# Second layer: context rows loaded early into a buffer shared with the first layer, attention scores alternating between two PSUM banks, and norm groups and scratch rearranged

A Trainium2 kernel in raw Bass, reviewed for correctness before it was run.

## The reference

~~~python
import numpy as np
import jax
import jax.numpy as jnp
def _softmax(x, axis=-1):
    return jax.nn.softmax(x, axis=axis)
def _gelu(x):
    return jax.nn.gelu(x, approximate=True)
def _silu(x):
    return jax.nn.silu(x)
def _sigmoid(x):
    return jax.nn.sigmoid(x)
def _layernorm(x, axis=-1, eps=1e-05):
    m = jnp.mean(x, axis=axis, keepdims=True)
    v = jnp.var(x, axis=axis, keepdims=True)
    return (x - m) / jnp.sqrt(v + eps)
def _scatter_add(tgt, idx, src, axis=0):
    return tgt.at[idx].add(src)
def _segment_sum(src, seg, n):
    return jax.ops.segment_sum(src, seg, n)
kernel_name = 'mk_xattn_ffn_d2_seqx_r4_5a370c'
def setup_inputs(seed: int=0):
    np.random.seed(seed)
    _w = jnp.asarray
    def _rec_inputs():
        import jax
        import jax.numpy as jnp
        _rk = jax.random.key(seed)
        x = -0.0003929 + 0.9999 * jax.random.normal(jax.random.fold_in(_rk, 1), (32, 128, 256), jnp.float32)
        _lenS = 128 - jax.random.randint(jax.random.fold_in(_rk, 7), (32,), 0, max(1, 128 // 4) + 1, jnp.int32)
        _lenS2 = 128 - jax.random.randint(jax.random.fold_in(_rk, 8), (32,), 0, max(1, 128 // 4) + 1, jnp.int32)
        _ctx_1024P = jax.random.normal(jax.random.fold_in(_rk, 11), (32, 16, 256), jnp.float32)
        _ctx_1024c = jax.random.dirichlet(jax.random.fold_in(_rk, 511), 0.3 * jnp.ones((16,), jnp.float32), (32, 128))
        _ctx_1024t = jnp.einsum('bsk,bkd->bsd', _ctx_1024c, _ctx_1024P)
        _ctx_1024t = _ctx_1024t * jax.lax.rsqrt(jnp.mean(jnp.square(_ctx_1024t)) + 1e-12) * 0.953939
        ctx_1024 = 2.81802e-05 + 1.00001 * (_ctx_1024t + 0.3 * jax.random.normal(jax.random.fold_in(_rk, 611), (32, 128, 256), jnp.float32))
        _validS = jnp.arange(128)[None, :] < _lenS[:, None]
        _validS2 = jnp.arange(128)[None, :] < _lenS2[:, None]
        _causal = jnp.tril(jnp.ones((128, 128), dtype=bool))
        mask_BxS_bk1 = jnp.broadcast_to(_validS[:, :], (32, 128))
        return (x, ctx_1024, mask_BxS_bk1)
    x, ctx_1024, mask_BxS_bk1 = _rec_inputs()
    def _L0_xattn_setup():
        import jax, jax.numpy as jnp
        import numpy as np
        B, L, D = (4, 1024, 256)
        key = jax.random.key(seed)
        k1, k2 = jax.random.split(key)
        Q = jax.random.normal(k1, (B, L, D), dtype=jnp.float32)
        K = jax.random.normal(k2, (B, L, D), dtype=jnp.float32)
        return {'Q': Q, 'K': K}
    _L0_xattn_all = _L0_xattn_setup()
    _L0_xattn_in = {k: v for k, v in _L0_xattn_all.items() if k in ()}
    del _L0_xattn_all
    def _L0_ffn_setup():
        import jax, jax.numpy as jnp
        import numpy as np
        TOP_K = 2
        key = jax.random.key(seed)
        k1, k2, k3, k4 = jax.random.split(key, 4)
        B, T, D, H, E = (2, 512, 256, 512, 8)
        x = jax.random.normal(k1, (B, T, D), dtype=jnp.float32)
        w12 = jax.random.normal(k2, (E, 2 * H, D), dtype=jnp.float32) * D ** (-0.5)
        w3 = jax.random.normal(k3, (E, D, H), dtype=jnp.float32) * H ** (-0.5)
        gate_w = jax.random.normal(k4, (E, D), dtype=jnp.float32) * D ** (-0.5)
        return {'x': x, 'w12': w12, 'w3': w3, 'gate_w': gate_w}
    _L0_ffn_all = _L0_ffn_setup()
    _L0_ffn_in = {k: v for k, v in _L0_ffn_all.items() if k in ('w12', 'w3', 'gate_w')}
    del _L0_ffn_all
    def _L1_xattn_setup():
        import jax, jax.numpy as jnp
        import numpy as np
        B, S, D = (16, 512, 256)
        NEG_BIG = 1000000000.0
        key0 = jax.random.key(seed)
        kq, kk, kv, km = jax.random.split(key0, 4)
        query = jax.random.normal(kq, (B, S, D), dtype=jnp.float32)
        key = jax.random.normal(kk, (B, S, D), dtype=jnp.float32)
        value = jax.random.normal(kv, (B, S, D), dtype=jnp.float32)
        mask = jax.random.randint(km, (B, S), 0, 2).astype(jnp.bool_)
        return {'query': query, 'key': key, 'value': value, 'mask': mask}
    _L1_xattn_all = _L1_xattn_setup()
    _L1_xattn_in = {k: v for k, v in _L1_xattn_all.items() if k in ()}
    del _L1_xattn_all
    def _L1_ffn_setup():
        import jax, jax.numpy as jnp
        import numpy as np
        EPS = 1e-05
        def rmsnorm(x):
            var = jnp.mean(jnp.square(x), axis=-1, keepdims=True)
            return x * jax.lax.rsqrt(var + 1e-06)
        def activation_quant(x):
            scale = 127.0 / jnp.clip(jnp.max(jnp.abs(x), axis=-1, keepdims=True), EPS, None)
            return jnp.clip(jnp.round(x * scale), -128, 127) / scale
        def weight_quant(w):
            scale = 1.0 / jnp.clip(jnp.mean(jnp.abs(w)), EPS, None)
            return jnp.clip(jnp.round(w * scale), -1, 1) / scale
        def bitlinear(x, w, b):
            xn = rmsnorm(x)
            xq = xn + jax.lax.stop_gradient(activation_quant(xn) - xn)
            wq = w + jax.lax.stop_gradient(weight_quant(w) - w)
            return jnp.einsum('bsi,oi->bso', xq, wq) + b
        key = jax.random.key(seed)
        k1, k2, k3 = jax.random.split(key, 3)
        B, S, D, H = (4, 512, 256, 1024)
        x = jax.random.normal(k1, (B, S, D), dtype=jnp.float32)
        w1 = jax.random.normal(k2, (H, D), dtype=jnp.float32) * D ** (-0.5)
        b1 = jnp.zeros((H,), dtype=jnp.float32)
        w2 = jax.random.normal(k3, (D, H), dtype=jnp.float32) * H ** (-0.5)
        b2 = jnp.zeros((D,), dtype=jnp.float32)
        return {'x': x, 'w1': w1, 'b1': b1, 'w2': w2, 'b2': b2}
    _L1_ffn_all = _L1_ffn_setup()
    _L1_ffn_in = {k: v for k, v in _L1_ffn_all.items() if k in ('w1', 'b1', 'w2', 'b2')}
    del _L1_ffn_all
    return {'x': x, 'ctx_1024': ctx_1024, 'mask_BxS_bk1': mask_BxS_bk1, 'L0_ffn_w12': _L0_ffn_in['w12'], 'L0_ffn_w3': _L0_ffn_in['w3'], 'L0_ffn_gate_w': _L0_ffn_in['gate_w'], 'L1_ffn_w1': _L1_ffn_in['w1'], 'L1_ffn_b1': _L1_ffn_in['b1'], 'L1_ffn_w2': _L1_ffn_in['w2'], 'L1_ffn_b2': _L1_ffn_in['b2']}
def reference(x, ctx_1024, mask_BxS_bk1, L0_ffn_w12, L0_ffn_w3, L0_ffn_gate_w, L1_ffn_w1, L1_ffn_b1, L1_ffn_w2, L1_ffn_b2):
    import jax
    import jax.numpy as jnp
    def _L0_xattn_ref(Q, K):
        import jax, jax.numpy as jnp
        import numpy as np
        B, L, D = (4, 1024, 256)
        scores = jnp.einsum('btd,bsd->bts', K, K)
        Lq = Q.shape[1]
        mask = jnp.tril(jnp.ones((Lq, Lq), dtype=scores.dtype))
        scores = scores * mask[None, :, :]
        Q_proj = jnp.einsum('bts,bsd->btd', scores, Q)
        return Q + Q_proj
    def _L0_ffn_ref(x, w12, w3, gate_w):
        import jax, jax.numpy as jnp
        import numpy as np
        TOP_K = 2
        E = gate_w.shape[0]
        H = w3.shape[-1]
        scores = jnp.einsum('btd,ed->bte', x, gate_w)
        topk_scores, topk_idx = jax.lax.top_k(scores, TOP_K)
        topk_probs = jax.nn.softmax(topk_scores, axis=-1)
        total_probs = jnp.sum(jax.nn.one_hot(topk_idx, E, dtype=topk_probs.dtype) * topk_probs[..., None], axis=-2)
        h12 = jnp.einsum('btd,ehd->bteh', x, w12)
        h1, h2 = (h12[..., :H], h12[..., H:])
        hidden = jax.nn.silu(h1) * h2
        expert_out = jnp.einsum('bteh,edh->bted', hidden, w3)
        y = jnp.sum(total_probs[..., None] * expert_out, axis=-2)
        return y
    def _L1_xattn_ref(query, key, value, mask):
        import jax, jax.numpy as jnp
        import numpy as np
        B, S, D = (16, 512, 256)
        NEG_BIG = 1000000000.0
        d = query.shape[-1]
        scale = 1.0 / jnp.sqrt(jnp.asarray(d, dtype=query.dtype))
        e = jnp.einsum('bid,bjd->bij', query, key) * scale
        m = mask.astype(query.dtype)[:, :, None]
        e = e - (1.0 - m) * NEG_BIG
        a = jax.nn.softmax(e, axis=-1)
        return jnp.einsum('bij,bjd->bid', a, value)
    def _L1_ffn_ref(x, w1, b1, w2, b2):
        import jax, jax.numpy as jnp
        import numpy as np
        EPS = 1e-05
        def rmsnorm(x):
            var = jnp.mean(jnp.square(x), axis=-1, keepdims=True)
            return x * jax.lax.rsqrt(var + 1e-06)
        def activation_quant(x):
            scale = 127.0 / jnp.clip(jnp.max(jnp.abs(x), axis=-1, keepdims=True), EPS, None)
            return jnp.clip(jnp.round(x * scale), -128, 127) / scale
        def weight_quant(w):
            scale = 1.0 / jnp.clip(jnp.mean(jnp.abs(w)), EPS, None)
            return jnp.clip(jnp.round(w * scale), -1, 1) / scale
        def bitlinear(x, w, b):
            xn = rmsnorm(x)
            xq = xn + jax.lax.stop_gradient(activation_quant(xn) - xn)
            wq = w + jax.lax.stop_gradient(weight_quant(w) - w)
            return jnp.einsum('bsi,oi->bso', xq, wq) + b
        h = bitlinear(x, w1, b1)
        h = jax.nn.gelu(h, approximate=False)
        return bitlinear(h, w2, b2)
    x = x + _L0_xattn_ref(_layernorm(x, axis=-1), ctx_1024)
    x = x + _L0_ffn_ref(_layernorm(x, axis=-1), L0_ffn_w12, L0_ffn_w3, L0_ffn_gate_w)
    x = x + _L1_xattn_ref(_layernorm(x, axis=-1), ctx_1024, ctx_1024, mask_BxS_bk1)
    x = x + _L1_ffn_ref(_layernorm(x, axis=-1), L1_ffn_w1, L1_ffn_b1, L1_ffn_w2, L1_ffn_b2)
    return x
_drawn_inputs = setup_inputs
def setup_inputs(seed=0):
    import zlib
    import numpy as np
    out = dict(_drawn_inputs(seed))
    spreads = {'L1_ffn_b1': (0.0, 2.0), 'L1_ffn_b2': (0.0, 2.0)}
    factors = {'L0_ffn_w12': 8.0,
     'L0_ffn_w3': 8.0,
     'L0_ffn_gate_w': 8.0,
     'L1_ffn_w1': 64.0,
     'L1_ffn_w2': 64.0}
    for name, (base, spread) in spreads.items():
        noise = np.random.default_rng([zlib.crc32(name.encode()), seed]).standard_normal(out[name].shape)
        drawn = base * np.exp(spread * noise) if base else spread * noise
        out[name] = jnp.asarray(drawn.astype(out[name].dtype))
    for name, factor in factors.items():
        out[name] = (out[name] * factor).astype(out[name].dtype)
    return out
~~~

## The kernel before

This version passed the check below.

Parts that the change does not touch are left out, as marked.

~~~python
from contextlib import ExitStack
import concourse.bass as bass
from concourse import mybir
ALU = mybir.AluOpType
ACT = mybir.ActivationFunctionType
DT = mybir.dt
F32, F32R, F16, BF16 = DT.float32, DT.float32r, DT.float16, DT.bfloat16
I32, U32, U8 = DT.int32, DT.uint32, DT.uint8
AX_X = mybir.AxisListType.X
P = 128
T = 32
D = 256
DC = D // P
E = 8
H = 512
HC = H // P
F = 1024
FC = F // P
Q = 4
NQ = T // Q
R = 2 * Q
NR = T // R
NB = 2 * T + E - 1
REGION = T * P + P
SPARE = E * REGION
Z_ROWS = SPARE + (E - 1) * P
ZP = 14
ZW = 2 * D + 8
PAD = NB * P
TOKENS = PAD + 2 * T * P
PRE = 2
WEIGH = 7
ZB = 4
READ = 8
LN_EPS = 1e-5
RMS_EPS = 1e-6
QUANT_EPS = 1e-5
NEG_BIG = 1e9
Z_SCALE = 1024.0
ROUND = 1.5 * 2.0 ** 23
LOW_MID = 0x4600
ROUND_LOW = ROUND + LOW_MID
LOW_STEP = 256.0
LOW_OFFSET = 6.0
RSQRT_SEED = 0x5F3759DF
HUGE = 3e38
# ... lines 47 to 86 left out
RSQRT_N = 11
# ... lines 88 to 100 left out
MOMENTS_N = 7
NORM_N = MOMENTS_N + 1 + RSQRT_N
# ... lines 103 to 107 left out
def build(nc, x, c_rows, c_turned, mask, w12, w3, gate, w1, b1, w2, b2, out):
    z_rows = nc.dram_tensor("z_rows", (Z_ROWS, ZW // 2), I32, kind="Internal").ap()
    token_rows = nc.dram_tensor("rows_of_tokens", (TOKENS, D), F32, kind="Internal").ap()
    b1_rows = nc.dram_tensor("b1_part_rows", (2, F), F32, kind="Internal").ap()
    whole = ExitStack()
    with whole:
        def sbw(name, shape, dt):
            return whole.enter_context(nc.sbuf_tensor(name, shape, dt))
        def sem(name):
            return whole.enter_context(nc.semaphore(name))
        PS = whole.enter_context(nc.psum_tensor("banks", [P, 8, 512], F32))
        X1 = sbw("x_rows", [P, T, D], F32)
        ident = sbw("ident", [P, P], F32)
        ident16 = sbw("ident16", [P, P], F16)
        rowmask = sbw("rowmask", [P, T], F32)
        moe = ExitStack()
        whole.enter_context(moe)
        def sbm(name, shape, dt):
            return moe.enter_context(nc.sbuf_tensor(name, shape, dt))
        W12 = sbm("w12_parts", [P, E, 2, DC, 2 * H], F16)
        W3H = sbm("w3_high", [P, E, HC, D], F32R)
        W3L = sbm("w3_low", [P, E, HC, D], F32R)
        blk_inv = sbm("blk_inv", [P, NB], F32)
        blk_exp = sbm("blk_exp", [P, NB], I32)
        blk_row = sbm("blk_row", [P, NB], I32)
        w12_raw = sbm("w12_last_in", [P, DC * 2 * H], F32)
        wsc = sbm("w12_scale", [P, E], F32)
        first_layer = layer0(nc, sem, sbm, PS, X1, ident, ident16, rowmask, W12, W3H, W3L, w12_raw, wsc, blk_exp,
                             blk_row, blk_inv, z_rows, token_rows, x, c_turned, gate, mask, w12, w3)
        moe.close()
        second_layer = layer1(nc, sem, PS, X1, ident, ident16, rowmask, token_rows, c_rows, c_turned, b1, b1_rows, b2,
                              w1, w2, out, *first_layer[5:])
        with nc.Block() as block:
            @block.sync
            def _(sp):
                first_layer[0](sp)
                second_layer[0](sp)
            @block.gpsimd
            def _(pool):
                first_layer[1](pool)
# ... lines 148 to 157 left out
            def _(dve):
                first_layer[4](dve)
                second_layer[4](dve)
def raw_w12(W12, w12_raw, e):
    if e == E - 1:
        return w12_raw[:, :]
# ... lines 164 to 166 left out
def layer0(nc, sem, sbm, PS, X1, ident, ident16, rowmask, W12, W3H, W3L, w12_raw, wsc, blk_exp, blk_row,
# ... lines 168 to 180 left out
    with st:
        def sb(name, shape, dt=F32):
            return st.enter_context(nc.sbuf_tensor(name, shape, dt))
# ... lines 184 to 214 left out
        LG = sb("logits", [P, 8, E])
# ... lines 216 to 227 left out
        LAID_OUT = 16 * (NQ + 1)
# ... lines 229 to 244 left out
        SCALE = 9
        SET_UP = 9
        NORM = 17
        PICK, PUT = 14, 7
        TABLES = 18
        TAILS = 16 * (E + 1)
# ... lines 251 to 268 left out
        ROUTES = ((0, 4), (4, 8), (8, 13), (13, 18), (18, 23), (23, 28), (28, 32))
# ... lines 270 to 276 left out
        STEPS = last_z[-1] + 8
# ... lines 278 to 284 left out
        if True:
            def sync0(sp):
                def load_x(g):
                    sp.dma_start(X1[:, Q * g:Q * g + Q, :], xd[:, Q * g:Q * g + Q, :]).then_inc(rows_in[g], 16)
                def load_c(h):
                    after(sp, sc_made, 2 * h - 2)
                    u = h % 2
                    sp.dma_start(cT[:, 2 * u:2 * u + 2, :], ctd[:, 2 * h:2 * h + 2, :]).then_inc(c_in[u], 16)
                def load_w12(e):
                    sp.dma_start(raw12(e), w12[:, e, :]).then_inc(w12_in[e], 16)
                def load_w3(e):
                    sp.dma_start(W3L[:, e, :, :].bitcast(F32), w3[:, e, :, :]).then_inc(w3_in if e else w3_in0, 16)
                sp.dma_start(gT[:, :, :], gate).then_inc(g_in, 16)
                sp.dma_start(mf[:, :], mask).then_inc(m_in, 16)
# ... lines 299 to 311 left out
                for g in range(NQ):
                    sp.wait_ge(x1_made, Q * g + Q)
                    sp.dma_start(by_token[:, 0, Q * g:Q * g + Q, :], X1[:, Q * g:Q * g + Q, :]).then_inc(laid_out, 16)
                sp.wait_ge(zeros_made, 1)
                sp.dma_start(by_token[:, 1, :, :], cT[:, 0:1, :].broadcast_to([P, T, D])).then_inc(laid_out, 16)
# ... lines 317 to 328 left out
            def pool0(pool):
                pool.memset(ones[:, :], 1.0).then_inc(ones_made, 1)
                pool.memset(ident[:, :], 0.0).then_inc(ones_made, 1)
                pool.wait_ge(ones_made, 2)
                pool.affine_select(out=tri[:, :], in_=ones[:, :], compare_op=ALU.is_ge, fill=0.0,
# ... lines 334 to 336 left out
                pool.wait_ge(made, 2)
                pool.tensor_copy(ident16[:, :], ident[:, :]).then_inc(made, 1)
                pool.tensor_copy(ones16[:, :], ones[:, :]).then_inc(made, 1)
                pool.affine_select(out=lower16[:, :], in_=ones[:, :], compare_op=ALU.is_gt, fill=0.0,
                                   base=0, pattern=[[1, P]], channel_multiplier=-1).then_inc(made, 1)
                def iota(ap, pattern, base):
                    pool.iota(ap, pattern, base=base, channel_multiplier=0,
                              allow_small_or_imprecise_dtypes=True).then_inc(made, 1)
                iota(rev_e[:, :], [[-1, E]], E)
                iota(exp_e[:, :], [[1, E + 1]], 0)
# ... lines 347 to 351 left out
                pool.iota(told[:, :, 0], [[P, T]], base=PAD + T * P, channel_multiplier=1,
                          allow_small_or_imprecise_dtypes=True).then_inc(made, 1)
                pool.iota(spill[:, :], [[P, NB]], base=0, channel_multiplier=1,
                          allow_small_or_imprecise_dtypes=True).then_inc(made, 1)
                def scatter(t):
                    pool.wait_ge(put, PUT * (route_of[t] + 1))
# ... lines 358 to 429 left out
            def pe0(pe):
                def scores(t):
                    after(pe, sm_made, t - 1)
                    pe.wait_ge(c_in[t // 2 % 2], 16 * (t // 4) + 16)
                    bank = PS[:, t % 2, 0:P]
                    for c in range(DC):
                        chunk = cT[:, t % Q, c * P:(c + 1) * P]
                        pe.matmul(bank, chunk, chunk, start=(c == 0), stop=False)
                    pe.matmul(bank, ident16[:, :], ident16[:, :], start=False, stop=True).then_inc(sc_made, 1)
                def product(t):
                    after(pe, x1_made, t - 1)
# ... lines 441 to 444 left out
                def turn_z(t):
                    after(pe, zt_kept, t - 1)
                    pe.wait_ge(z_made, t + 1)
                    for c in range(DC):
                        mm = pe.transpose(PS[:, 4 + t % 2, c * P:(c + 1) * P], z[:, t % 2, c * P:(c + 1) * P], ident[:, :])
                    mm.then_inc(zt_made, 1)
                def logits(t):
                    r = route_of[t]
# ... lines 453 to 490 left out
            def dve0(dve):
# ... lines 492 to 682 left out
                dve.wait_ge(m_in, 16)
                v.tensor_scalar(rowmask[:, :], mf[:, :], -NEG_BIG, NEG_BIG, ALU.mult, ALU.add).then_inc(set_up, 1)
                dve.wait_ge(set_up, SET_UP)
                for t in range(Q):
# ... lines 687 to 727 left out
    with st:
        def sb(name, shape, dt=F32):
            return st.enter_context(nc.sbuf_tensor(name, shape, dt))
# ... lines 731 to 743 left out
        MOVED = [32 * len(range(k, T, ZP)) for k in range(ZP)]
# ... lines 745 to 751 left out
        if True:
# ... lines 753 to 768 left out
            def pool1(pool):
# ... lines 770 to 784 left out
                def hand_out(j):
# ... lines 786 to 788 left out
                    pool.indirect_dma_start(token_rows[:, :], bass.IndirectOffsetOnAxis(ap=dest[:, j:j + 1], axis=0),
                                            X1[:, j % T, :], None, compute_op=ALU.add).then_inc(moved_out[j % ZP], 16)
                for e in range(PRE, E):
                    prepare(e)
# ... lines 793 to 798 left out
            def pe1(pe):
# ... lines 800 to 805 left out
                def up(j, u):
                    for half, made in ((0, h1_made), (1, h2_made)):
                        for hc in range(HC):
                            at = half * H + hc * P
                            n = 0
                            for c in range(DC):
                                for zp, wp in ((0, 0), (1, 0), (0, 1)):
# ... lines 813 to 816 left out
                                    n += 1
                        mm.then_inc(made, 1)
                def down(j, u, e):
                    pe.wait_ge(gl_made, j + 1)
                    after(pe, ye_made, j - 1)
                    n = 0
                    for c in range(HC):
                        for gg, w in ((gh, W3L), (gh, W3H), (gl, W3H)):
# ... lines 825 to 828 left out
                            if n == 3 * HC - 2:
                                may_go_up(j + 2)
                    mm.then_inc(yo_made, 1)
                pe.wait_ge(sm_made, T)
                pe.wait_ge(x1_made, T)
# ... lines 834 to 849 left out
            def act1(act):
# ... lines 851 to 860 left out
                def keep_y(j, u):
                    after(act, moved_out[(j - T) % ZP], moved(j - T) if j >= T else 0)
                    act.wait_ge(weighed, WEIGH * (j // READ + 1))
                    act.wait_ge(yo_made, j + 1)
                    a.activation(X1[:, j % T, :], PS[:, 6 + u, 0:D], ACT.Copy, scale=weight[:, j:j + 1]).then_inc(ye_made, 1)
                act.wait_ge(tables, TABLES)
                act.wait_ge(laid_out, LAID_OUT)
# ... lines 868 to 937 left out
            act1(act)
        def tensor(pe):
            pe0(pe)
            pe1(pe)
        def vector(dve):
            dve0(dve)
            dve1(dve)
    return sync, gpsimd, scalar, tensor, vector, w_ready, rows_in
RB = 2 * R
def layer1(nc, sem, PS, X1, ident, ident16, rowmask, token_rows, cd, ctd, b1, b1_rows, b2, w1, w2, od, steps_done, x_in):
    st = ExitStack()
    with st:
        def sb(name, shape, dt=F32):
            return st.enter_context(nc.sbuf_tensor(name, shape, dt))
        w1q = sb("w1_ternary", [P, DC, F], F16)
        w2q = sb("w2_ternary", [P, FC, D], F16)
        wmean = sb("w_means", [P, 2])
        wmore = sb("w_means_by_step", [P, 2])
        magic = sb("magic", [P, 3])
        b3 = sb("b1_parts", [P, F], F32R)
        b2b = sb("b2_rows", [P, D])
        st3 = sb("x3_moments", [P, T, 6])
        low_sel = sb("mid_shares", [P, 2], F16)
        one16 = sb("ones16_ffn", [P, P], F16)
        w2mid = sb("w2_mid_parts", [P, D], F16)
        b1c = sb("b1_in", [P, F // P])
        bhl = sb("b1_high_low", [P, 2, F // P], F32R)
        cs = sb("c1_in", [P, R, D])
        cTs = sb("c1_T_in", [P, R, DC * P])
        ones = sb("ones_ffn", [P, P])
        wst = sb("w_ffn_in", [P, 2, DC * F])
        sums = sb("abs_sums", [P, 2])
        rec = sb("w_scales", [P, 2])
        rows = sb("expert_rows_in", [P, RB, D])
        qT = sb("q_T", [P, 2, D])
        qs = sb("q_neg", [P, R, D])
        ne = sb("neg_scores", [P, Q, P])
        least = sb("neg_max", [P, Q])
        pr = sb("exps", [P, Q, P])
        pT = sb("exps_T", [P, 2, P])
        total = sb("exp_sums", [P, Q])
        inv = sb("exp_invs", [P, Q])
        stt = sb("moments1_in", [P, T, 6])
        var, rst, gap = (sb(n, [P, R]) for n in ("vars1", "rstds1", "mean_gaps1"))
        qsc, qbi = sb("q_scales", [P, T]), sb("q_biases", [P, T])
        b_in, b1_moved = sem("b_in"), sem("b1_moved")
        b3_made = sem("b1_parts")
        c_in = [sem(f"c1_in{k}") for k in range(R)]
        r_in = [sem(f"rows_in{k}") for k in range(R)]
        w_in = [sem("w1_in"), sem("w2_in")]
        w_summed, w_total, scales_made, magic_made, w_round, w_sign = (sem("w_" + n) for n in (
            "summed", "totalled", "scales", "magic", "rounded", "ternary"))
        x2_own, x2_stat, norms_made, q_made = (sem("a1_" + n) for n in ("x2", "x2_stat", "norms", "q"))
        qt_made, qt_kept, sc_made, ne_made, p_made = (sem("a1_" + n) for n in (
            "q_turned", "q_turned_kept", "scores", "neg_scores", "exps"))
        pt_made, pt_kept, inv_made, o_made, x3_made, x3_stat = (sem("a1_" + n) for n in (
            "pt_made", "pt_kept", "inverse", "out", "x3", "x3_stat"))
        LINKS = 16
        NORMS = ((0, Q), (Q, R)) + tuple((t, t + R) for t in range(R, T, R))
        norm_of = [[t0 <= t < t1 for t0, t1 in NORMS].index(True) for t in range(T)]
        taken_at = {s: [t for t in ((R + s, R + Q + s) if s < Q else (R + Q + s,)) if t < T] for s in range(T)}
        summed = list(range(R)) + [t for s in range(T) for t in taken_at[s]]
        sums_done = {t: i + 1 for i, t in enumerate(summed)}
        d = sb("x_centred", [P, R, D])
        xb = sb("x_plus_b2", [P, R, D])
        t1 = sb("x_rounded", [P, Q, D])
        x1T = sb("x_steps_T", [P, 2, DC * P], F16)
        h = sb("hidden_ffn", [P, R, F])
        junk = sb("squares", [P, F], BF16)
        t2 = sb("h_rounded", [P, Q, F])
        hT = sb("h_steps_T", [P, 2, FC * P], F16)
# ... lines 1009 to 1019 left out
        xt_made, xt_kept, h_made, gelu_made, sq_made, am2_made = (sem("f_" + n) for n in (
            "xt_made", "xt_kept", "h_psum", "gelu", "squares", "amax2"))
        links2, t2_made, ht_made, ht_kept, y_made, fin_made = (sem("f_" + n) for n in (
            "links2", "h_rounded", "ht_made", "ht_kept", "y_psum", "final"))
        o_out = [sem(f"out_stored{k}") for k in range(Q)]
        bt_made, bt_kept = sem("f_alpha_turned"), sem("f_alpha_kept")
        NORMED = tuple((t, t + R) for t in range(0, T, R))
        L1, L2 = 7, 5 + RSQRT_N
        LATE = 9
        XT, BT, YS = 7, 6, (5, 0)
        def low_half(a):
            return a.bitcast(F16).rearrange("p (d two) -> p d two", two=2)[:, :, 0]
        def at(i, k):
            return bass.ds(R * i + k, 1)
        def x_row(i, k):
            return X1[:, at(i, k), :].rearrange("p a d -> p (a d)")
        if True:
            def sync(sp):
                sp.wait_ge(steps_done, E + 1)
                by_token = token_rows[PAD:, :].rearrange("(n t p) d -> p n t d", n=2, p=P)
                def load_x(g):
                    sp.dma_start(X1[:, Q * g:Q * g + Q, :], by_token[:, 0, Q * g:Q * g + Q, :]).then_inc(x_in[g], 16)
                def load_rows(t):
                    after(sp, x2_own, sums_done[t - R] if t >= R else 0)
                    sp.dma_start(rows[:, t % RB, :], by_token[:, 1, t, :]).then_inc(r_in[t % R], 16)
                def load(t):
                    after(sp, o_made, t - (R - 1))
                    sp.dma_start(cTs[:, t % R, :], ctd[:, t:t + 1, :]).then_inc(c_in[t % R], 16)
                    sp.dma_start(cs[:, t % R, :], cd[:, t:t + 1, :]).then_inc(c_in[t % R], 16)
                def load_w(n, part):
                    cols = slice(part * 512, (part + 1) * 512)
                    sp.dma_start(wst[:, n, cols], (w1, w2)[n].rearrange("p c w -> p (c w)")[:, cols]).then_inc(w_in[n], 16)
                sp.dma_start(b1c[:, :], b1.rearrange("(p c) -> p c", c=F // P)).then_inc(b1_moved, 16)
                load_x(0)
                for t in range(Q):
                    load_rows(t)
                load(0)
                load_x(1)
# ... lines 1058 to 1069 left out
                sp.wait_ge(b3_made, 2)
                sp.dma_start(b1_rows.rearrange("r (p c) -> p r c", c=F // P), bhl[:, :, :].bitcast(F32)).then_inc(b1_moved, 16)
                sp.dma_start(b2b[:, :], b2.partition_broadcast(P)).then_inc(b_in, 16)
                for t in range(R, T):
                    load(t)
# ... lines 1075 to 1081 left out
                    if t == 2 * R:
                        sp.wait_ge(b1_moved, 32)
                        sp.wait_ge(magic_made, 9)
                        sp.dma_start(b3[0:2, :].bitcast(F32), b1_rows[:, :]).then_inc(b1_moved, 16)
                        sp.dma_start(b3[2:3, :].bitcast(F32), b1_rows[0:1, :]).then_inc(b1_moved, 16)
                for t in range(T):
                    sp.wait_ge(fin_made, t + 1)
                    sp.dma_start(od[:, t, :], fin[:, t % Q, :]).then_inc(o_out[t % Q], 16)
                sp.wait_ge(b_in, 16)
                for k in range(Q):
                    sp.wait_ge(o_out[k], 16 * NQ)
            def gpsimd(pool):
                pool.wait_ge(steps_done, E + 1)
                pool.memset(ones[:, :], 1.0).then_inc(magic_made, 1)
                pool.memset(magic[:, 0:1], ROUND).then_inc(magic_made, 1)
                pool.memset(magic[:, 1:2], -ROUND).then_inc(magic_made, 1)
                pool.memset(one16[:, :], 1.0).then_inc(magic_made, 1)
                for n, value in enumerate((-4.0, -2.0)):
                    pool.memset(low_sel[:, n:n + 1], value).then_inc(magic_made, 1)
                pool.memset(magic[:, 2:3], -LOW_OFFSET).then_inc(magic_made, 1)
                pool.memset(b3[:, :].bitcast(F32), 0.0).then_inc(magic_made, 1)
                pool.memset(ialT[:, :, :].bitcast(F32), 0.0).then_inc(magic_made, 1)
                def centre(t):
                    after(pool, t1_made, t - (R - 1))
                    pool.wait_ge(fnorms, 2 + NORM_N * [t0 <= t < t1 for t0, t1 in NORMED].index(True))
                    pool.tensor_tensor(d[:, t % R, :], X1[:, t, :], fmean[:, t:t + 1].broadcast_to([P, D]), ALU.subtract)\
                        .then_inc(d_made, 1)
# ... lines 1109 to 1114 left out
                def add_b2(t):
                    after(pool, fin_made, t - (R - 1))
                    pool.wait_ge(x3_made, T)
                    pool.wait_ge(b_in, 16)
                    pool.tensor_tensor(xb[:, t % R, :], X1[:, t, :], b2b[:, :], ALU.add).then_inc(xb_made, 1)
                for t in range(R):
                    centre(t)
# ... lines 1122 to 1131 left out
            def scalar(act):
                act.wait_ge(steps_done, E + 1)
                a = nc.scalar
                def make_q(i, k):
# ... lines 1136 to 1140 left out
                def keep_turned(i, k):
                    after(act, sc_made, R * i + (k - 1))
                    act.wait_ge(qt_made, R * i + (k + 1))
                    a.activation(qT[:, k % 2, :], PS[:, k % 2, 0:D], ACT.Copy).then_inc(qt_kept, 1)
                def exps(i, k):
                    after(act, pt_made, R * i + (k - 3))
                    after(act, inv_made, R * i + (k - 3))
                    act.wait_ge(ne_made, R * i + (k + 1))
                    a.activation(pr[:, k % Q, :], ne[:, k % Q, :], ACT.Exp, scale=-1.0,
                                 bias=least[:, k % Q:k % Q + 1], accum_out=total[:, k % Q:k % Q + 1]).then_inc(p_made, 1)
# ... lines 1151 to 1156 left out
                def size_w(n):
                    act.wait_ge(w_in[n], 64)
                    a.activation(wq(n), wst[:, n, :], ACT.Abs, accum_out=sums[:, n:n + 1]).then_inc(w_summed, 1)
                def round_w(n):
                    act.wait_ge(magic_made, 7)
# ... lines 1162 to 1180 left out
                def keep_xt(t):
                    after(act, h_made, t - 1)
                    act.wait_ge(xt_made, t + 1)
                    a.activation(x1T[:, t % 2, :], PS[:, XT, 0:P].bitcast(F16), ACT.Identity, bias=magic[:, 2:3]).then_inc(xt_kept, 1)
                def keep_b(b):
                    act.wait_ge(magic_made, 9)
                    after(act, h_made, Q * (b - 1))
                    act.wait_ge(bt_made, b + 1)
                    a.activation(ialT[0:3, b % 2, :], PS[0:3, BT, :], ACT.Copy).then_inc(bt_kept, 1)
                def gelu(t):
                    after(act, t2_made, t - (R - 1))
# ... lines 1192 to 1217 left out
            def tensor(pe):
                pe.wait_ge(steps_done, E + 1)
                def turn(i, k):
                    after(pe, qt_kept, R * i + (k - 1))
                    pe.wait_ge(q_made, R * i + (k + 1))
                    for c in range(DC):
                        mm = pe.transpose(PS[:, k % 2, c * P:(c + 1) * P], qs[:, k, c * P:(c + 1) * P], ident[:, :])
                    mm.then_inc(qt_made, 1)
                def scores(i, k):
                    after(pe, ne_made, R * i + k)
                    pe.wait_ge(qt_kept, R * i + (k + 1))
                    pe.wait_ge(c_in[k], 32 * i + 32)
                    for c in range(DC):
                        mm = pe.matmul(PS[:, 2, 0:P], qT[:, k % 2, c * P:(c + 1) * P],
                                       cTs[:, k, c * P:(c + 1) * P], start=(c == 0), stop=(c == DC - 1))
                    mm.then_inc(sc_made, 1)
                def turn_p(i, k):
                    after(pe, pt_kept, R * i + k)
                    pe.wait_ge(p_made, R * i + (k + 1))
                    pe.transpose(PS[:, 3, 0:P], pr[:, k % Q, :], ident[:, :]).then_inc(pt_made, 1)
                def product(i, k):
                    after(pe, x3_made, R * i + (k - 1))
                    pe.wait_ge(pt_kept, R * i + (k + 1))
                    pe.matmul(PS[:, 4 + k % 2, 0:D], pT[:, k % 2, :],
                              cs[:, k, :], start=True, stop=True)\
                        .then_inc(o_made, 1)
                def group(i):
                    for k in range(R):
                        at_tile(turn, i, k, 0)
                        at_tile(scores, i, k, 1)
                        at_tile(turn_p, i, k, 2)
                        at_tile(product, i, k, 3)
                        if i == 2 and k in (2, 3):
                            total(k - 2)
                def total(n):
                    pe.wait_ge(magic_made, 7)
                    pe.wait_ge(w_summed, n + 1)
                    pe.matmul(PS[:, 6, n:n + 1], ones[:, :], sums[:, n:n + 1], start=True, stop=True).then_inc(w_total, 1)
                def mid_sums():
                    pe.wait_ge(w_sign, 2)
                    pe.wait_ge(scales_made, 4)
                    for c in range(FC):
                        mm = pe.matmul(PS[0:2, 6, 0:D], low_sel[:, :], w2q[:, c, :], start=(c == 0), stop=(c == FC - 1))
                    mm.then_inc(w_mid, 1)
                for i in range(NR):
                    group(i)
                mid_sums()
                group(NR)
                def turn_x(t):
                    after(pe, xt_kept, t)
                    pe.wait_ge(t1_made, t + 1)
                    for c in range(DC):
                        mm = pe.transpose(PS[:, XT, 0:P].bitcast(F16)[:, c * P:(c + 1) * P],
                                          low_half(t1[:, t % Q, c * P:(c + 1) * P]), ident16[:, :])
                    mm.then_inc(xt_made, 1)
                def turn_b(b):
                    pe.wait_ge(links1, L1 * (b + 1))
                    after(pe, bt_kept, b)
                    for n in range(Q):
                        mm = pe.transpose(PS[0:3, BT, n * P:(n + 1) * P], ial3[:, n, :].bitcast(F32), ident[:, :])
                    mm.then_inc(bt_made, 1)
                def up(t):
                    if t % Q == 0:
# ... lines 1281 to 1287 left out
                    for half in range(2):
                        mm = pe.matmul(PS[:, 1 + half, :], ialT[:, t // Q % 2, (t % Q) * P:(t % Q + 1) * P],
                                       b3[:, half * 512:(half + 1) * 512], start=False, stop=True)
                    mm.then_inc(h_made, 1)
                def turn_h(t):
                    if t == 0:
# ... lines 1294 to 1297 left out
                    for c in range(FC):
                        mm = pe.transpose(PS[:, 3 + t % 2, :].bitcast(F16)[:, c * P:(c + 1) * P],
                                          low_half(t2[:, t % Q, c * P:(c + 1) * P]), ident16[:, :])
                    mm.then_inc(ht_made, 1)
                def down(t):
                    after(pe, fin_made, t - 1)
                    pe.wait_ge(ht_kept, t + 1)
                    bank = PS[:, YS[t % 2], 0:D]
                    pe.matmul(bank, one16[0:2, :], w2mid[0:2, :], start=True, stop=False)
                    for c in range(FC):
                        mm = pe.matmul(bank, hT[:, t % 2, c * P:(c + 1) * P], w2q[:, c, :], start=False, stop=(c == FC - 1))
                    mm.then_inc(y_made, 1)
                pe.wait_ge(w2_mid, 1)
                turn_b(0)
                turn_x(0)
                pe.wait_ge(b1_moved, 64)
                pe.wait_ge(qt_kept, T)
                pe.wait_ge(ne_made, T)
                for s in range(T + LATE):
                    if s + 1 < T:
                        turn_x(s + 1)
                    if s < T:
                        up(s)
                    if s % Q == 1 and s + 3 < T:
                        turn_b(s // Q + 1)
                    if 0 <= s - 7 < T:
                        down(s - 7)
                    if 0 <= s - 5 < T:
                        turn_h(s - 5)
            def vector(dve):
                dve.wait_ge(steps_done, E + 1)
                v = nc.vector
                def sum_own(t):
                    dve.wait_ge(x_in[t // Q], 32)
                    dve.wait_ge(r_in[t % R], 16 * (t // R) + 16)
                    v.tensor_tensor(X1[:, t, :], X1[:, t, :], rows[:, t % RB, :], ALU.add).then_inc(x2_own, 1)
                def moments_x(t):
                    dve.wait_ge(x2_own, sums_done[t])
                    v.bn_stats(stt[:, t, :], X1[:, t, :]).then_inc(x2_stat, 1)
                def norms(b):
                    part = slice(*NORMS[b])
                    dve.wait_ge(x2_stat, part.stop)
                    ch = Chain(dve, norms_made, LINKS * b)
                    s_in = stt[:, part, :]
                    n = part.stop - part.start
                    vr, r, g = (a[:, 0:n] for a in (var, rst, gap))
                    m, u, vs, gs = (PS[:, 7, 256 + R * k:256 + R * k + n] for k in range(4))
                    ch.post(v.tensor_tensor(m, s_in[:, :, 1], s_in[:, :, 4], ALU.add))
                    ch.post(v.tensor_tensor(g, s_in[:, :, 1], s_in[:, :, 4], ALU.subtract))
                    ch.post(v.tensor_tensor(vs, s_in[:, :, 2], s_in[:, :, 5], ALU.add))
                    yield
                    ch.join()
                    ch.post(v.tensor_scalar(vr, vs, 1.0 / D, LN_EPS, ALU.mult, ALU.add))
                    ch.post(v.tensor_tensor(gs, g, g, ALU.mult))
                    yield
                    ch.join()
# ... lines 1354 to 1380 left out
                    ch.post(v.tensor_scalar(qsc[:, part], r, -0.375 / 16.0, None, ALU.mult))
                    yield
                    ch.join()
                    ch.post(v.scalar_tensor_tensor(out=qbi[:, part], in0=m, scalar=-0.5, in1=qsc[:, part],
                                                   op0=ALU.mult, op1=ALU.mult))
                    assert ch.n == LINKS
                def masked(i, k):
                    after(dve, p_made, R * i + (k - 3))
                    dve.wait_ge(sc_made, R * i + (k + 1))
                    v.tensor_scalar(ne[:, k % Q, :], PS[:, 2, 0:P], rowmask[:, at(i, k)], HUGE, ALU.add, ALU.min,
                                    accum_out=least[:, k % Q:k % Q + 1]).then_inc(ne_made, 1)
                def invert(i, k):
                    after(dve, x3_made, R * i + (k - 3))
                    dve.wait_ge(p_made, R * i + (k + 1))
                    v.reciprocal(inv[:, k % Q:k % Q + 1], total[:, k % Q:k % Q + 1]).then_inc(inv_made, 1)
                def add_out(i, k):
                    dve.wait_ge(o_made, R * i + (k + 1))
                    dve.wait_ge(inv_made, R * i + (k + 1))
                    v.scalar_tensor_tensor(out=x_row(i, k), in0=PS[:, 4 + k % 2, 0:D], scalar=inv[:, k % Q:k % Q + 1],
                                           in1=x_row(i, k), op0=ALU.mult, op1=ALU.add).then_inc(x3_made, 1)
                def moments_x3(i, k):
                    apart(dve, x3_made, R * i + (k + 1))
                    v.bn_stats(st3[:, at(i, k), :].rearrange("p a s -> p (a s)"), x_row(i, k)).then_inc(x3_stat, 1)
                def group(i):
                    for k in range(R):
# ... lines 1406 to 1427 left out
                        if s == 22:
                            dve.wait_ge(scales_made, 4)
                            v.tensor_scalar(wmore[:, :], wmean[:, :], LOW_STEP / 127.0, None, ALU.mult).then_inc(scales_made, 1)
                        if T - Q <= s < T + Q:
                            largest_x(s - (T - Q))
                        if T <= s < T + Q:
                            advance(first_x, 2)
                def b1_parts():
                    dve.wait_ge(b1_moved, 16)
                    v.tensor_copy(bhl[:, 0, :], b1c[:, :]).then_inc(b3_made, 1)
                    dve.wait_ge(b3_made, 1)
                    v.tensor_tensor(bhl[:, 1, :], b1c[:, :], bhl[:, 0, :].bitcast(F32), ALU.subtract).then_inc(b3_made, 1)
                def mean_of(n):
                    dve.wait_ge(w_total, n + 1)
                    v.tensor_scalar(wmean[:, n:n + 1], PS[:, 6, n:n + 1], 1.0 / (D * F), QUANT_EPS, ALU.mult, ALU.max)\
                        .then_inc(scales_made, 1)
                    dve.wait_ge(scales_made, 2 * n + 1)
                    v.reciprocal(rec[:, n:n + 1], wmean[:, n:n + 1]).then_inc(scales_made, 1)
                CHAIN_AT = {s: b for b, s0 in enumerate((0, 4, 12, 20)) for s in range(s0, s0 + 3)}
                CHAIN_AT = {s: b + 1 for s, b in CHAIN_AT.items()}
                FFN_AT = {s: n for n, s0 in enumerate((15, 23, 31)) for s in range(s0, s0 + 5)}
                coming = [norms(b) for b in range(len(NORMS))]
                for t0 in (0, Q):
                    for t in range(t0, t0 + Q):
                        sum_own(t)
                    for t in range(t0, t0 + Q):
                        moments_x(t)
                    if t0 == 0:
# ... lines 1456 to 1541 left out
                def finish(t):
                    after(dve, o_out[t % Q], 16 * (t // Q))
                    dve.wait_ge(links2, L2 * (t // Q + 1))
                    dve.wait_ge(xb_made, t + 1)
                    dve.wait_ge(y_made, t + 1)
                    v.scalar_tensor_tensor(out=fin[:, t % Q, :], in0=PS[:, YS[t % 2], 0:D], scalar=be[:, t % R:t % R + 1],
                                           in1=xb[:, t % R, :], op0=ALU.mult, op1=ALU.add).then_inc(fin_made, 1)
                def mid_parts():
                    dve.wait_ge(w_mid, 1)
                    v.tensor_copy(w2mid[0:2, :], PS[0:2, 6, 0:D]).then_inc(w2_mid, 1)
                normed = [ffn_norms(t0, t1, NORM_N * n) for n, (t0, t1) in enumerate(NORMED)]
                first_x = scale_x(0)
                for i in range(NR):
                    group(i)
                mid_parts()
                group(NR)
                chain_h, chain_x = iter(()), iter(())
                for s in range(T + LATE):
                    if s % Q == 0 and s + Q < T:
# ... lines 1561 to 1590 left out
def kernel(x, ctx_1024, mask_BxS_bk1, L0_ffn_w12, L0_ffn_w3, L0_ffn_gate_w, L1_ffn_w1, L1_ffn_b1, L1_ffn_w2, L1_ffn_b2):
# ... lines 1592 to 1611 left out
    for name, a in laid.items():
        a = np.ascontiguousarray(a)
        arrays[f"in_{name}"] = a
        args.append(nc.dram_tensor(f"in_{name}", a.shape, mybir.dt.from_np(a.dtype), kind="ExternalInput").ap())
    out = nc.dram_tensor("out", (P, T, D), F32, kind="ExternalOutput").ap()
# ... lines 1617 to 1620 left out
~~~

## The change

The change lets the second layer start sooner and keeps the tensor engine from stalling on the mask step. The buffer that held the last expert's raw weights now outlives the expert layer and becomes the ring of context rows. Its first eight tiles can therefore be loaded once all expert weights are prepared, before the first layer has finished. Scores alternate between banks 2 and 6, the weight totals and mid sums move to bank 7, the norm scratch moves from PSUM to SBUF, and tiles 8 to 15 are normalised in two groups of four.

~~~diff
--- before.py
+++ after.py
@@ -119,8 +119,9 @@
         X1 = sbw("x_rows", [P, T, D], F32)
         ident = sbw("ident", [P, P], F32)
         ident16 = sbw("ident16", [P, P], F16)
         rowmask = sbw("rowmask", [P, T], F32)
+        w12_raw = sbw("w12_last_in", [P, DC * 2 * H], F32)
         moe = ExitStack()
         whole.enter_context(moe)
         def sbm(name, shape, dt):
             return moe.enter_context(nc.sbuf_tensor(name, shape, dt))
@@ -129,14 +130,13 @@
         W3L = sbm("w3_low", [P, E, HC, D], F32R)
         blk_inv = sbm("blk_inv", [P, NB], F32)
         blk_exp = sbm("blk_exp", [P, NB], I32)
         blk_row = sbm("blk_row", [P, NB], I32)
-        w12_raw = sbm("w12_last_in", [P, DC * 2 * H], F32)
         wsc = sbm("w12_scale", [P, E], F32)
         first_layer = layer0(nc, sem, sbm, PS, X1, ident, ident16, rowmask, W12, W3H, W3L, w12_raw, wsc, blk_exp,
                              blk_row, blk_inv, z_rows, token_rows, x, c_turned, gate, mask, w12, w3)
         moe.close()
-        second_layer = layer1(nc, sem, PS, X1, ident, ident16, rowmask, token_rows, c_rows, c_turned, b1, b1_rows, b2,
+        second_layer = layer1(nc, sem, PS, X1, ident, ident16, rowmask, w12_raw, token_rows, c_rows, c_turned, b1, b1_rows, b2,
                               w1, w2, out, *first_layer[5:])
         with nc.Block() as block:
             @block.sync
             def _(sp):
@@ -943,9 +943,9 @@
             dve0(dve)
             dve1(dve)
     return sync, gpsimd, scalar, tensor, vector, w_ready, rows_in
 RB = 2 * R
-def layer1(nc, sem, PS, X1, ident, ident16, rowmask, token_rows, cd, ctd, b1, b1_rows, b2, w1, w2, od, steps_done, x_in):
+def layer1(nc, sem, PS, X1, ident, ident16, rowmask, w12_raw, token_rows, cd, ctd, b1, b1_rows, b2, w1, w2, od, steps_done, x_in):
     st = ExitStack()
     with st:
         def sb(name, shape, dt=F32):
             return st.enter_context(nc.sbuf_tensor(name, shape, dt))
@@ -961,9 +961,9 @@
         one16 = sb("ones16_ffn", [P, P], F16)
         w2mid = sb("w2_mid_parts", [P, D], F16)
         b1c = sb("b1_in", [P, F // P])
         bhl = sb("b1_high_low", [P, 2, F // P], F32R)
-        cs = sb("c1_in", [P, R, D])
+        cs = w12_raw[:, :].rearrange("p (t d) -> p t d", t=R)
         cTs = sb("c1_T_in", [P, R, DC * P])
         ones = sb("ones_ffn", [P, P])
         wst = sb("w_ffn_in", [P, 2, DC * F])
         sums = sb("abs_sums", [P, 2])
@@ -978,8 +978,9 @@
         total = sb("exp_sums", [P, Q])
         inv = sb("exp_invs", [P, Q])
         stt = sb("moments1_in", [P, T, 6])
         var, rst, gap = (sb(n, [P, R]) for n in ("vars1", "rstds1", "mean_gaps1"))
+        small = sb("norm_numbers1", [P, Q, R])
         qsc, qbi = sb("q_scales", [P, T]), sb("q_biases", [P, T])
         b_in, b1_moved = sem("b_in"), sem("b1_moved")
         b3_made = sem("b1_parts")
         c_in = [sem(f"c1_in{k}") for k in range(R)]
@@ -992,12 +993,14 @@
             "q_turned", "q_turned_kept", "scores", "neg_scores", "exps"))
         pt_made, pt_kept, inv_made, o_made, x3_made, x3_stat = (sem("a1_" + n) for n in (
             "pt_made", "pt_kept", "inverse", "out", "x3", "x3_stat"))
         LINKS = 16
-        NORMS = ((0, Q), (Q, R)) + tuple((t, t + R) for t in range(R, T, R))
+        NORMS = ((0, Q), (Q, R), (R, R + Q), (R + Q, 2 * R)) + tuple((t, t + R) for t in range(2 * R, T, R))
         norm_of = [[t0 <= t < t1 for t0, t1 in NORMS].index(True) for t in range(T)]
-        taken_at = {s: [t for t in ((R + s, R + Q + s) if s < Q else (R + Q + s,)) if t < T] for s in range(T)}
-        summed = list(range(R)) + [t for s in range(T) for t in taken_at[s]]
+        taken_at = {n: [R + n] for n in range(Q)}
+        taken_at.update({Q + n: [R + Q + 2 * n, R + Q + 2 * n + 1] for n in range(Q)})
+        taken_at.update({n: [R + Q + n] for n in range(R, T - R - Q)})
+        summed = list(range(R)) + [t for s in range(T) for t in taken_at.get(s, ())]
         sums_done = {t: i + 1 for i, t in enumerate(summed)}
         d = sb("x_centred", [P, R, D])
         xb = sb("x_plus_b2", [P, R, D])
         t1 = sb("x_rounded", [P, Q, D])
@@ -1025,17 +1028,23 @@
         bt_made, bt_kept = sem("f_alpha_turned"), sem("f_alpha_kept")
         NORMED = tuple((t, t + R) for t in range(0, T, R))
         L1, L2 = 7, 5 + RSQRT_N
         LATE = 9
-        XT, BT, YS = 7, 6, (5, 0)
+        XT, BT, YS, SC = 7, 6, (5, 0), (2, 6)
         def low_half(a):
             return a.bitcast(F16).rearrange("p (d two) -> p d two", two=2)[:, :, 0]
         def at(i, k):
             return bass.ds(R * i + k, 1)
         def x_row(i, k):
             return X1[:, at(i, k), :].rearrange("p a d -> p (a d)")
         if True:
             def sync(sp):
+                def load_c(t):
+                    after(sp, o_made, t - (R - 1))
+                    sp.dma_start(cs[:, t % R, :], cd[:, t:t + 1, :]).then_inc(c_in[t % R], 16)
+                sp.wait_ge(steps_done, E)
+                for t in range(R):
+                    load_c(t)
                 sp.wait_ge(steps_done, E + 1)
                 by_token = token_rows[PAD:, :].rearrange("(n t p) d -> p n t d", n=2, p=P)
                 def load_x(g):
                     sp.dma_start(X1[:, Q * g:Q * g + Q, :], by_token[:, 0, Q * g:Q * g + Q, :]).then_inc(x_in[g], 16)
@@ -1044,9 +1053,10 @@
                     sp.dma_start(rows[:, t % RB, :], by_token[:, 1, t, :]).then_inc(r_in[t % R], 16)
                 def load(t):
                     after(sp, o_made, t - (R - 1))
                     sp.dma_start(cTs[:, t % R, :], ctd[:, t:t + 1, :]).then_inc(c_in[t % R], 16)
-                    sp.dma_start(cs[:, t % R, :], cd[:, t:t + 1, :]).then_inc(c_in[t % R], 16)
+                    if t >= R:
+                        load_c(t)
                 def load_w(n, part):
                     cols = slice(part * 512, (part + 1) * 512)
                     sp.dma_start(wst[:, n, cols], (w1, w2)[n].rearrange("p c w -> p (c w)")[:, cols]).then_inc(w_in[n], 16)
                 sp.dma_start(b1c[:, :], b1.rearrange("(p c) -> p c", c=F // P)).then_inc(b1_moved, 16)
@@ -1223,13 +1233,13 @@
                     for c in range(DC):
                         mm = pe.transpose(PS[:, k % 2, c * P:(c + 1) * P], qs[:, k, c * P:(c + 1) * P], ident[:, :])
                     mm.then_inc(qt_made, 1)
                 def scores(i, k):
-                    after(pe, ne_made, R * i + k)
+                    after(pe, ne_made, R * i + (k - 1))
                     pe.wait_ge(qt_kept, R * i + (k + 1))
                     pe.wait_ge(c_in[k], 32 * i + 32)
                     for c in range(DC):
-                        mm = pe.matmul(PS[:, 2, 0:P], qT[:, k % 2, c * P:(c + 1) * P],
+                        mm = pe.matmul(PS[:, SC[k % 2], 0:P], qT[:, k % 2, c * P:(c + 1) * P],
                                        cTs[:, k, c * P:(c + 1) * P], start=(c == 0), stop=(c == DC - 1))
                     mm.then_inc(sc_made, 1)
                 def turn_p(i, k):
                     after(pe, pt_kept, R * i + k)
@@ -1251,14 +1261,14 @@
                             total(k - 2)
                 def total(n):
                     pe.wait_ge(magic_made, 7)
                     pe.wait_ge(w_summed, n + 1)
-                    pe.matmul(PS[:, 6, n:n + 1], ones[:, :], sums[:, n:n + 1], start=True, stop=True).then_inc(w_total, 1)
+                    pe.matmul(PS[:, 7, n:n + 1], ones[:, :], sums[:, n:n + 1], start=True, stop=True).then_inc(w_total, 1)
                 def mid_sums():
                     pe.wait_ge(w_sign, 2)
                     pe.wait_ge(scales_made, 4)
                     for c in range(FC):
-                        mm = pe.matmul(PS[0:2, 6, 0:D], low_sel[:, :], w2q[:, c, :], start=(c == 0), stop=(c == FC - 1))
+                        mm = pe.matmul(PS[0:2, 7, 0:D], low_sel[:, :], w2q[:, c, :], start=(c == 0), stop=(c == FC - 1))
                     mm.then_inc(w_mid, 1)
                 for i in range(NR):
                     group(i)
                 mid_sums()
@@ -1307,13 +1317,13 @@
                     for c in range(FC):
                         mm = pe.matmul(bank, hT[:, t % 2, c * P:(c + 1) * P], w2q[:, c, :], start=False, stop=(c == FC - 1))
                     mm.then_inc(y_made, 1)
                 pe.wait_ge(w2_mid, 1)
+                pe.wait_ge(ne_made, T)
                 turn_b(0)
                 turn_x(0)
                 pe.wait_ge(b1_moved, 64)
                 pe.wait_ge(qt_kept, T)
-                pe.wait_ge(ne_made, T)
                 for s in range(T + LATE):
                     if s + 1 < T:
                         turn_x(s + 1)
                     if s < T:
@@ -1340,9 +1350,9 @@
                     ch = Chain(dve, norms_made, LINKS * b)
                     s_in = stt[:, part, :]
                     n = part.stop - part.start
                     vr, r, g = (a[:, 0:n] for a in (var, rst, gap))
-                    m, u, vs, gs = (PS[:, 7, 256 + R * k:256 + R * k + n] for k in range(4))
+                    m, u, vs, gs = (small[:, k, 0:n] for k in range(4))
                     ch.post(v.tensor_tensor(m, s_in[:, :, 1], s_in[:, :, 4], ALU.add))
                     ch.post(v.tensor_tensor(g, s_in[:, :, 1], s_in[:, :, 4], ALU.subtract))
                     ch.post(v.tensor_tensor(vs, s_in[:, :, 2], s_in[:, :, 5], ALU.add))
                     yield
@@ -1386,9 +1396,9 @@
                     assert ch.n == LINKS
                 def masked(i, k):
                     after(dve, p_made, R * i + (k - 3))
                     dve.wait_ge(sc_made, R * i + (k + 1))
-                    v.tensor_scalar(ne[:, k % Q, :], PS[:, 2, 0:P], rowmask[:, at(i, k)], HUGE, ALU.add, ALU.min,
+                    v.tensor_scalar(ne[:, k % Q, :], PS[:, SC[k % 2], 0:P], rowmask[:, at(i, k)], HUGE, ALU.add, ALU.min,
                                     accum_out=least[:, k % Q:k % Q + 1]).then_inc(ne_made, 1)
                 def invert(i, k):
                     after(dve, x3_made, R * i + (k - 3))
                     dve.wait_ge(p_made, R * i + (k + 1))
@@ -1438,13 +1448,13 @@
                     dve.wait_ge(b3_made, 1)
                     v.tensor_tensor(bhl[:, 1, :], b1c[:, :], bhl[:, 0, :].bitcast(F32), ALU.subtract).then_inc(b3_made, 1)
                 def mean_of(n):
                     dve.wait_ge(w_total, n + 1)
-                    v.tensor_scalar(wmean[:, n:n + 1], PS[:, 6, n:n + 1], 1.0 / (D * F), QUANT_EPS, ALU.mult, ALU.max)\
+                    v.tensor_scalar(wmean[:, n:n + 1], PS[:, 7, n:n + 1], 1.0 / (D * F), QUANT_EPS, ALU.mult, ALU.max)\
                         .then_inc(scales_made, 1)
                     dve.wait_ge(scales_made, 2 * n + 1)
                     v.reciprocal(rec[:, n:n + 1], wmean[:, n:n + 1]).then_inc(scales_made, 1)
-                CHAIN_AT = {s: b for b, s0 in enumerate((0, 4, 12, 20)) for s in range(s0, s0 + 3)}
+                CHAIN_AT = {s: b for b, s0 in enumerate((0, 4, 7, 12, 20)) for s in range(s0, s0 + 3)}
                 CHAIN_AT = {s: b + 1 for s, b in CHAIN_AT.items()}
                 FFN_AT = {s: n for n, s0 in enumerate((15, 23, 31)) for s in range(s0, s0 + 5)}
                 coming = [norms(b) for b in range(len(NORMS))]
                 for t0 in (0, Q):
@@ -1547,9 +1557,9 @@
                     v.scalar_tensor_tensor(out=fin[:, t % Q, :], in0=PS[:, YS[t % 2], 0:D], scalar=be[:, t % R:t % R + 1],
                                            in1=xb[:, t % R, :], op0=ALU.mult, op1=ALU.add).then_inc(fin_made, 1)
                 def mid_parts():
                     dve.wait_ge(w_mid, 1)
-                    v.tensor_copy(w2mid[0:2, :], PS[0:2, 6, 0:D]).then_inc(w2_mid, 1)
+                    v.tensor_copy(w2mid[0:2, :], PS[0:2, 7, 0:D]).then_inc(w2_mid, 1)
                 normed = [ffn_norms(t0, t1, NORM_N * n) for n, (t0, t1) in enumerate(NORMED)]
                 first_x = scale_x(0)
                 for i in range(NR):
                     group(i)
~~~

## The check

The check is the build for the chip, then a run in the instruction-level simulator with its race detector on. The run must end, and the outputs must be finite and agree with the reference within bounds. The ways it can end:

A. it passes
B. a data race: two accesses to the same memory (SBUF, PSUM or DRAM) that nothing orders, a PSUM bank conflict among them
C. a semaphore race: a wait that different increments can meet, or an increment or clear that is not ordered with a wait and can change what the wait sees
D. deadlock or hang: instructions wait on each other for ever, whether the build finds the cycle, the simulator stops, or the run times out
E. NaN or inf turns up in an output or on the way
F. wrong values: finite, but they differ from the reference by more than the check allows
G. a read of memory that was never written or still holds another tile's data, or an access out of bounds
H. the build refuses the kernel: no space, an operand or instruction that the hardware rules do not allow, or a check of the builder such as low-precision accumulation
I. the chip stops the program with an error

## The review, before the run

**Early load into `w12_raw`.** This place deserves the least trust, because `prepare` is not shown. `cs` now aliases the last expert's raw weights, and SP writes it after `sp.wait_ge(steps_done, E)`.
- `steps_done` is layer 0's `w_ready`. Every layer-1 engine waits for `E + 1`, which fits one increment per prepared expert plus a final one.
- Expert `E - 1` is the last one prepared (`for e in range(PRE, E): prepare(e)`) and the only one whose raw data sits in `w12_raw`. Its increment must follow both fp16 parts, so the raw reads are over by then.
- `w12_raw` is now allocated in `whole`, before `moe`. No other layer-0 or layer-1 tensor shares its bytes. All remaining layer-1 buffers still wait for `E + 1`.
- Shape: `DC * 2 * H` is 2048, which is 8 × 256, so the rearrange fits.

**`c_in` counts.** Tiles 0–7 get 16 from the early `load_c` and 16 from `cTs` in `load`. Later tiles get 32 from `load`, through `if t >= R: load_c(t)`. PE waits `32 * i + 32`, which needs both transfers complete. Slot reuse is held by `o_made` at `t - 7`, as before.

**Score banks 2 and 6.** `scores` for tile n waits `ne_made >= n - 1`, so `masked(n - 2)`, the last reader of the same bank, is done. R is 8, so the parity of `k` carries over between groups. `masked` uses the same `SC[k % 2]`. The `qT` and `ne` rings keep their own waits.

**Bank 6 into the FFN phase.** `turn_b(0)` writes bank 6, and `pe.wait_ge(ne_made, T)` now stands before it. DVE's last `masked` needs only scores that PE has already issued, so this closes no cycle.

**Bank 7.**
- The norm scratch has left it. `total` writes it, `mean_of` reads it, and `mid_sums` waits `scales_made >= 4`, which follows both reads.
- `mid_parts` is covered by `w2_mid` before `turn_x(0)` writes the bank.
- `total(1)` against `mean_of(0)` has the same form as it had in bank 6. The relaxed score wait removes no ordering there: at that step `turn_p(17)` waits for `p_made` 18, which already implies `masked(17)`.
- A hidden DVE scratch in bank 7, in `ffn_norms` for example, would break this. All eight banks serve PE in the FFN phase, where the last of those chains would run, so such a scratch is unlikely.

**Norm groups.**
- `taken_at` gives 8–11 at steps 0–3, pairs 12–19 at steps 4–7, and 20–31 at steps 8–19. Each tile appears once and in ascending order, so `x2_stat >= part.stop` is a true prefix count.
- Chains 1–5 run at steps 0, 4, 7, 12 and 20, three steps each. Their last tiles are taken at or before steps 3, 5, 11 and 19 for chains 2–5, so no chain waits for a later DVE instruction.
- Tile 12 needs chain 3, which ends at step 9. Tile 16 already had the narrower margin of chain end 14.

**Chain 2 to chain 3 scratch.** `qbi` reads `m` at step 6 and the next chain rewrites `m` at step 7. The wait on `x2_stat` 16 does not cover that read. Both instructions are on the in-order DVE, and a `sum_own`/`moments_x` pair with its wait on `x2_own` should fall between them.

**Rows ring.** `sums_done[t]` is now `t + 1`. Row 20 waits for 13 sums (step 4) instead of 10. DVE reaches step 4 with the first eight context tiles, so SP cannot lock it out.

**Build.** SBUF grows by 128 bytes in layer 1, with visible use near 188 KiB against about 208 KiB. `taken_at` now lacks keys from 20 up. The hidden DVE loop runs `s` to 39, already past the old keys. It must guard or use `.get`, but a `taken_at[s]` under `s < T` would raise.

**Numerics.** Every formula is unchanged. `small` columns are written before they are read.

Chances: A 86%, B 5%, C 1%, D 2%, E 0.5%, F 1%, G 1%, H 3%, I 0.5%.
Forecast: A

## The result

The version failed with a data race.

~~~text
RaceCondition: Single-core race (core 0)
WRITE(norm_numbers1) without proper synchronization with prior op READ(norm_numbers1) which is DVE instruction #883, but this WRITE is only synchronized with DVE instructions through #882.
Prior Instruction I-16988 : DVE TensorScalarPtr wait:S[a1_norms]>=47 out=[dt.float32@q_biases_set+8:[[32, 128], [1, 4]]] in=[dt.float32@norm_numbers1_set:[[32, 128], [1, 4]], -0.5, dt.float32@q_scales_set+8:[[32, 128], [1, 4]]] op0=AluOpType.mult reverse0=False op1=AluOpType.mult reverse1=False apply_transpose=False is_tensor_scalar_addr=False is_scalar_tensor_tensor=True is_tensor_tensor_scan=False negate_second_output=False  update:S[a1_norms]++1
Current Instruction I-17010 : DVE TensorTensor wait:S[a1_x2_stat]>=16 out=[dt.float32@norm_numbers1_set:[[32, 128], [1, 4]]] in=[dt.float32@moments1_in_set+73:[[192, 128], [6, 4]], dt.float32@moments1_in_set+76:[[192, 128], [6, 4]]] op=AluOpType.add  update:S[a1_norms]++1
~~~

## The repair

A later version passed the same check. Against the failing version:

~~~diff
--- before.py
+++ after.py
@@ -1341,18 +1341,19 @@
                     dve.wait_ge(x_in[t // Q], 32)
                     dve.wait_ge(r_in[t % R], 16 * (t // R) + 16)
                     v.tensor_tensor(X1[:, t, :], X1[:, t, :], rows[:, t % RB, :], ALU.add).then_inc(x2_own, 1)
                 def moments_x(t):
                     dve.wait_ge(x2_own, sums_done[t])
                     v.bn_stats(stt[:, t, :], X1[:, t, :]).then_inc(x2_stat, 1)
                 def norms(b):
                     part = slice(*NORMS[b])
                     dve.wait_ge(x2_stat, part.stop)
+                    after(dve, norms_made, LINKS * b)
                     ch = Chain(dve, norms_made, LINKS * b)
                     s_in = stt[:, part, :]
                     n = part.stop - part.start
                     vr, r, g = (a[:, 0:n] for a in (var, rst, gap))
                     m, u, vs, gs = (small[:, k, 0:n] for k in range(4))
                     ch.post(v.tensor_tensor(m, s_in[:, :, 1], s_in[:, :, 4], ALU.add))
                     ch.post(v.tensor_tensor(g, s_in[:, :, 1], s_in[:, :, 4], ALU.subtract))
                     ch.post(v.tensor_tensor(vs, s_in[:, :, 2], s_in[:, :, 5], ALU.add))
                     yield
~~~

## Why

**The fault.** `norms` uses one scratch tensor for every group: `m, u, vs, gs = (small[:, k, 0:n] for k in range(4))`. The last link of a chain reads `m` when it makes `qbi`, with `in0=m`. The first link of the next chain overwrites it with `ch.post(v.tensor_tensor(m, ...))`. Before that write, the only wait shown in `norms` is `dve.wait_ge(x2_stat, part.stop)`. That wait concerns the new group's moments and says nothing about the old group's last read.

**Which pair.** The prior instruction waits for `S[a1_norms]>=47`, and 47 = 2 × 16 + 15. It is therefore link 16 of chain 2, and `q_biases_set+8` with count 4 confirms tiles 8–11. The current instruction waits for `S[a1_x2_stat]>=16` and reads moments from +73 = 12 × 6 + 1. It is the first link of chain 3, for tiles 12–15. Link 16 raises `a1_norms` to 48, and nothing waits for 48 before the write. The checker finds DVE ordered only through #882, while the read is #883.

**Why this boundary only.** The `x2_stat` wait can order the scratch by accident, when the last moments it counts are issued after the previous chain ends. The steps below take `taken_at` and `CHAIN_AT` as step numbers of the vector loop, whose body is partly left out.

- Before the change: chain 1 ended at step 2, and chain 2 waited for 16 moments, the last at step 3. Chain 2 ended at step 6, and chain 3 waited for tile 23 at step 11. Chain 3 ended at step 14, and chain 4 waited for tile 31 at step 19. Each was covered.
- After the change, covered: chain 1 ends at step 2 and tile 11 comes at step 3. Chain 3 ends at step 9 and tile 23 comes at step 11. Chain 4 ends at step 14 and tile 31 comes at step 19.
- After the change, not covered: chain 2 has steps 4–6, and chain 3 begins at step 7. Chain 3 waits for tile 15, which `taken_at` puts at step 5, before chain 2's last step.

Splitting tiles 8–15 into two groups and starting the second directly after the first removed the accidental order. Giving `small` one copy for all groups made the two chains meet. The previous version also kept one copy, in bank 7, so the move to SBUF is not by itself the fault.

**The repair.** The one added line is `after(dve, norms_made, LINKS * b)`. For chain 3 it waits for 48, the increment of the very instruction that reads `m`. `assert ch.n == LINKS` fixes 16 increments per chain, so the threshold is exact at every boundary. The increment belongs to an instruction earlier in the same DVE stream, so the wait can be met as long as the previous chain was fully issued; the repaired version passed. It is a real order between the read and the write, so it cures the race. It also covers `var`, `rst` and `gap`, which are shared in the same way.

The early context load into `w12_raw`, the score banks 2 and 6, and the moves to bank 7 are untouched by the repair and passed with it.

**Not settled.** The lines that place `advance`, `sum_own` and `moments_x` within a step are left out, so which instruction is #882 is not shown. A second copy of `small`, alternating by `b`, might also help (not run), but `var`, `rst` and `gap` would still be shared.

## On a chip

Probably only the checker objects, though no run on a chip is shown. The Trainium skill's PSUM page says VectorE's queue is strict FIFO, and its VectorE page says that the pipe drains after every operation, though a next operation that is not held starts earlier; the stale data it measures between two DVE operations comes from reads after writes, not from a write after a read as here. If the write did overtake the read, `qbi` for tiles 8–11 would be built from the sums of tiles 12–15.

## The review in hindsight

The review found the exact place. It wrote that "`qbi` reads `m` at step 6 and the next chain rewrites `m` at step 7" and that "The wait on `x2_stat` 16 does not cover that read." Both statements fit the report, which gives no step numbers.

It then closed the point with "Both instructions are on the in-order DVE, and a `sum_own`/`moments_x` pair with its wait on `x2_own` should fall between them." The first half is true but is no order for this check, and the second does not rest on a printed line. The order inside a step is left out, and a wait helps only if meeting it implies that `qbi` has finished. The report, with coverage ending at #882, shows that no such wait came first.

The in-order engine was no answer either. The code itself joins on `norms_made` between dependent links of one chain, all on DVE, which shows that program order is not taken as sufficient here.

Printed lines allowed a firmer step. The semaphore that marks the end of the read is `norms_made`, at 48, and no shown line makes DVE wait for 48. Comparing each chain's end with the step of tile `part.stop - 1`, before and after, singles out this one boundary as newly uncovered. With the doubt still open, 5% for B was too little. The review gave its least trust to the `w12_raw` load instead, which was sound.

## What to carry to other kernels

When a change splits groups or moves them closer together, take every scratch tensor they share and find the wait that follows the last read of the previous group. A wait meant for other data may have ordered the reuse only through the old timing, so recompute that at each boundary with step numbers. For this check, program order on DVE did not order a read before the write that reuses its bytes, so look for the semaphore wait between them. Here the cure was to wait for the increment of the last reader itself.
